# A change to a kernel

A Trainium2 kernel in raw Bass. Each change is traced through the code before it is run; then its result is given, and at the end why.

## The inputs

From the reference program:

~~~python
kernel_name = 'mk_decoder_preln_d1_seqx_r8_eb07d1'
~~~

The reference program's inputs, by name, type and shape:

~~~text
x: float32 [4, 256, 256]
ctx_2048: float32 [4, 512, 256]
mask_1xSxS2_ff0: float32 [1, 256, 512]
L0_attn_W_DKV: float32 [256, 64]
L0_attn_b_DKV: float32 [64]
L0_attn_W_UK: float32 [64, 256]
L0_attn_b_UK: float32 [256]
L0_attn_W_UV: float32 [64, 256]
L0_attn_b_UV: float32 [256]
L0_attn_W_DQ: float32 [256, 64]
L0_attn_b_DQ: float32 [64]
L0_attn_W_UQ: float32 [64, 256]
L0_attn_b_UQ: float32 [256]
L0_attn_W_QR: float32 [64, 64]
L0_attn_b_QR: float32 [64]
L0_attn_W_KR: float32 [256, 64]
L0_attn_b_KR: float32 [64]
L0_xattn_Wq: float32 [256, 2048]
L0_xattn_bq: float32 [2048]
L0_xattn_Wk: float32 [256, 512]
L0_xattn_bk: float32 [512]
L0_xattn_Wv: float32 [256, 512]
L0_xattn_bv: float32 [512]
L0_xattn_Wo: float32 [2048, 256]
L0_xattn_qn_w: float32 [128]
L0_xattn_kn_w: float32 [128]
L0_ffn_gate_w: float32 [15, 256]
L0_ffn_w1: float32 [15, 176, 256]
L0_ffn_w2: float32 [15, 256, 176]
L0_ffn_w3: float32 [15, 176, 256]
L0_ffn_sw1: float32 [176, 256]
L0_ffn_sw2: float32 [256, 176]
L0_ffn_sw3: float32 [176, 256]
~~~

## The kernel

This version passes the check below. Parts that the changes do not touch are left out, as marked.

~~~python
from contextlib import ExitStack
import numpy as np
import concourse.bass as bass
from concourse import mybir
F32 = mybir.dt.float32
F32R = mybir.dt.float32r
ALU = mybir.AluOpType
ACT = mybir.ActivationFunctionType
X = mybir.AxisListType.X
P = 128
B, T, D = 4, 256, 256
NT = B * T // P
TB = T // P
C = D // P
LN_EPS = 1e-5
NH, DC = 16, 64
DH, DR = D // NH, DC // NH
DQ = DH + DR
HW = 64
KS = 3 * DQ
KM = KS + 2
VW = 32
NP = NH // 2
SA_SCALE = float(DQ) ** -0.5
SE, XH, KV, HD = 512, 16, 4, 128
KT_ = SE // P
GR = XH // KV
GW = GR * HD
RMS_EPS = 1e-6
XSCALE = float(HD) ** -0.5
NE, INTER = 15, 176
IH = INTER // 2
EW = 16
XG = 4
NSLOT = (2 * B * T - NE) // P + NE
FINITE_LOW = -3.0e38
def xattn_tasks():
    tasks = {}
    def put(slot, *task):
        tasks.setdefault(slot, []).append(task)
    for b in range(B):
        lead = 8 * (4 * b - 2) if b else -19
        own = 8 * (4 * b - 1) if b else -10
        put(lead + 0, "LNV", b)
        put(lead + 0, "CT", b, 0)
        put(lead + 2, "CT", b, 1)
        put(lead + 2, "LNW", b)
        put(lead + 3, "XT", b)
        for kt in range(KT_):
            put(own - 3 + kt, "KP", b, kt)
            put(own - 1 + kt, "SS", "K", b, kt)
            put(own + 1 + kt, "VP", b, kt)
        put(own + 2, "VE", "K", b)
        put(own + 3, "NW", "K", b)
    for n in range(B * KV):
        own = 8 * (n - 1) if n else -10
        for qt in range(TB):
            put(own - 1 + 2 * qt, "QP", n, qt)
            put(own + 1 + 2 * qt, "SS", "Q", n, qt)
        put(own + 3, "VE", "Q", n)
        put(own + 4, "NW", "Q", n)
        put(own + (4 if n % KV else 5), "KT", n)
        for qt in range(TB):
            put(own + 5 + qt, "QT", n, qt)
        put(own + 6, "VS", n)
    return tasks
EVACUATED = ("CT", "XT", "KP", "VP", "QP", "KT", "QT")
def layer(nc, x, ctx_in, mask, W_DKV, b_DKV, W_UK, b_UK, W_UV, b_UV, W_DQ, b_DQ, W_UQ, b_UQ, W_QR, b_QR,
          W_KR, b_KR, Wq, bq, Wk, bk, Wv, bv, Wo, qn_w, kn_w, gate_wT, w13T, w2T, rope_cs, out):
    es = ExitStack()
    with es:
        def sb(name, shape, dt=F32, stack=es):
            return stack.enter_context(nc.sbuf_tensor(name, shape, dt))
        def sem(name):
            return es.enter_context(nc.semaphore(name))
        ps = [es.enter_context(nc.psum_tensor(f"bank{i}", [P, 512], F32)) for i in range(8)]
        xs = sb("xs", [P, NT, D])
        ident = sb("ident", [P, P])
        OFF_K, OFF_V, OFF_Q, W_COLS = 0, C * KV * HD, 2 * C * KV * HD, 2 * C * KV * HD + C * XH * HD
        Wkvq = [sb(f"Wkvq{i}", [P, W_COLS], F32R) for i in "hl"]
        bias_hl = sb("bias_hl", [98, 2, 512], F32R)
# ... lines 82 to 86 left out
        lnv = sb("lnv", [P, 16])
        r0 = sb("r0", [P, 16])
        nwt = sb("nwt", [P, 16])
        rln = sb("rln", [P, NT])
        upper = sb("upper", [P, P])
        onesf = sb("onesf", [P, P])
        iota_e = sb("iota_e", [P, EW])
        iota_t = sb("iota_t", [P, NT])
        iota_j = sb("iota_j", [P, 32])
        esA = ExitStack()
        es.enter_context(esA)
        w1 = sb("w1", [P, C, 192], F32, esA)
        w2kv = sb("w2kv", [DC, 2 * D], F32, esA)
        w2q = sb("w2q", [P, D + DC], F32, esA)
        b1 = sb("b1", [P, 192], F32, esA)
        b2 = sb("b2", [P, 832], F32, esA)
        cs = sb("cs", [P, TB, 2, 4], F32, esA)
        xn = sb("xn", [P, 2, D], F32, esA)
        xnT = sb("xnT", [P, 2, C, P], F32, esA)
        c1 = sb("c1", [P, 2, 128], F32, esA)
        rr = sb("rr", [P, 3, 2, DC], F32, esA)
        cT = sb("cT", [P, 2, P], F32, esA)
        cat = sb("cat", [P, 2, 2, NH, DQ], F32, esA)
        rp1 = sb("rp1", [P, 2 * NH, DR], F32, esA)
        rp2 = sb("rp2", [P, 2 * NH, DR], F32, esA)
        qks = sb("qks", [P, 2, 2, NH, HW], F32R, esA)
        wraw = sb("wraw", [P, 2, 512], F32, esA)
        braw = sb("braw", [6, 512], F32, esA)
        bsp = [sb(f"bsp{i}", [6, 512], F32R, esA) for i in "hl"]
        qkw = sb("qkw", [P, 2], F32, esA)
        zeros = sb("zeros", [P, D], F32, esA)
        qkT = sb("qkT", [P, 2, NP, B * T], F32R, esA)
        va = sb("va", [P, NT, NH, VW], F32, esA)
        oTs = sb("oTs", [P, 2, 2 * T], F32, esA)
        mneg = sb("mneg", [P, 2, TB, NH], F32, esA)
        msp = sb("msp", [P, TB, 2, 2, NP], F32R, esA)
        mT = sb("mT", [32, 2, T], F32R, esA)
# ... lines 124 to 170 left out
        before = sb("before", [P, NT + 1, EW], F32, esF)
# ... lines 172 to 185 left out
        hT = sb("hT", [IH, 2, 2, P], F32, esF)
        ys = sb("ys", [P, 2, D], F32, esF)
        yg = [sb(f"yg{i}", [P, NT, D], F32, esF) for i in range(2)]
        esF.close()
        xg_dram = nc.dram_tensor("rows_by_slot", (NSLOT * P, D), F32, kind="Internal").ap()
        yg_dram = nc.dram_tensor("results_by_slot", (NSLOT * P, D), F32, kind="Internal").ap()
        ld_small, ld_b, ld_mask, ld_ctx, st_out, mrow = [
            sem(n) for n in ("ld_small", "ld_b", "ld_mask", "ld_ctx", "st_out", "mrow_moved")]
        act_self, dve_self, pool_self = sem("act_self"), sem("dve_self"), sem("pool_self")
        consts = sem("consts_ready")
        w_read, w_split, b_split, qkw_read = sem("w_chunk_read"), sem("w_split"), sem("b_split"), sem("qkw_read")
        var_ready, r0_ready, rln_ready = sem("var_ready"), sem("r0_ready"), sem("rln_ready")
        xn_ready, xnT_ps, xnT_ready, c_ps, c_ready, cT_ps, cT_ready, kvq_ps, cat_ready = [
            sem(n) for n in ("xn_ready", "xnT_ps", "xnT_ready", "c_ps", "c_ready", "cT_ps", "cT_ready",
                             "kvq_ps", "cat_ready")]
        kvq_read = sem("kvq_read")
        hi_ready, lo_ready, qk_ps, qkA, qkD = [sem(n) for n in ("hi_ready", "lo_ready", "qk_ps", "qk_by_act", "qk_by_dve")]
        s1_ps, s1_max, m_hi, m_lo, mT_ps, mT_ready = [
            sem(n) for n in ("s1_ps", "s1_max", "m_hi", "m_lo", "mT_ps", "mT_ready")]
        sT_ps, pTs_ready, o_ps, oTs_ready, o_rows, x1_ready = [
            sem(n) for n in ("sT_ps", "pTs_ready", "o_ps", "oTs_ready", "o_rows", "x1_ready")]
        ld_x = [sem(f"ld_x{i}") for i in range(2)]
        m_ps, ctx_hi, ctx_lo, xT_hi, xT_lo = [sem(n) for n in ("m_ps", "ctx_hi", "ctx_lo", "xT_hi", "xT_lo")]
        bias_placed, wo_high, wo_split, w_high = [sem(n) for n in ("bias_placed", "wo_high", "wo_split", "w_high")]
# ... lines 210 to 217 left out
        ld_e, zeroed, zero_src = [sem(n) for n in ("ld_experts", "xg_zeroed", "zero_src")]
# ... lines 219 to 235 left out
            for g in range(KV):
                chunks.append((OFF_Q + XH * HD * c + GW * g, Wq[rows, g * GW:(g + 1) * GW]))
        wo_chunks = [Wo[i * 2 * P:(i + 1) * 2 * P, :].rearrange("(h p) n -> p h n", p=P) for i in range(XH // 2)]
        def stage_slots():
            return range(NT + 4)
        TURN_BANKS = (5, 6, 7, 2)
        M_LAG, P2_LAG, PV_LAG, TURN_LAG = 17, 24, 2, 3
        UNITS = B * NH
        side = {}
        tasks = xattn_tasks()
        FIRST, LAST = min(tasks), 8 * B * KV + 7
        for s in range(FIRST, LAST):
            for task in tasks.get(s, ()):
# ... lines 249 to 259 left out
        def released(task):
            kind, *a = task
            if kind in ("KP", "QP"):
                return raw_ready, norm_unit[(kind[0], *a)] + 1
            return {"CT": lambda b, c: (ctx_lo, C * b + c + 1), "XT": lambda b: (xT_lo, b + 1),
                    "VP": lambda b, kt: (v_ready, KT_ * b + kt + 1), "KT": lambda n: (kT_lo, n + 1),
                    "QT": lambda n, qt: (qT_lo, TB * n + qt + 1)}[kind](*a)
        def products_of(s):
            return [t for t in tasks.get(s - 1, ()) if t[0] in EVACUATED]
        def other_work(s):
            return [t for t in tasks.get(s, ()) if t[0] not in EVACUATED]
        def side_bank(task):
            return ps[6 + side[task] % 2]
        block = es.enter_context(nc.Block())
        @block.sync
        def _(sp):
            sp.dma_start(xs[:, 0:TB, :], x_dram[:, 0:TB, :]).then_inc(ld_x[0], 16)
            sp.dma_start(xs[:, TB:NT, :], x_dram[:, TB:NT, :]).then_inc(ld_x[1], 16)
            w1_parts = ((0, W_DKV), (DC, W_DQ), (2 * DC, W_KR))
            for off, w in w1_parts:
                sp.dma_start(w1[:, :, off:off + DC], w.rearrange("(c p) n -> p c n", p=P)).then_inc(ld_small, 16)
            for off, v, n in ((0, b_DKV, DC), (DC, b_DQ, DC), (2 * DC, b_KR, DC)):
                sp.dma_start(b1[:, off:off + n], v.rearrange("(a n) -> a n", a=1).to_broadcast([P, n])).then_inc(ld_small, 16)
            sp.dma_start(w2kv[:, 0:D], W_UK).then_inc(ld_small, 16)
            sp.dma_start(w2kv[:, D:2 * D], W_UV).then_inc(ld_small, 16)
            sp.dma_start(w2q[DC:P, 0:D], W_UQ).then_inc(ld_small, 16)
            sp.dma_start(w2q[DC:P, D:D + DC], W_QR).then_inc(ld_small, 16)
            for off, v, n in ((0, b_UK, D), (D, b_UV, D), (2 * D, b_UQ, D), (3 * D, b_QR, DC)):
                sp.dma_start(b2[:, off:off + n], v.rearrange("(a n) -> a n", a=1).to_broadcast([P, n])).then_inc(ld_small, 16)
            sp.dma_start(cs[:], rope_cs).then_inc(ld_small, 16)
            for row, v in ((0, bq), (4, bk), (5, bv)):
                sp.dma_start(braw[row:row + v.shape[0] // 512, :], v.rearrange("(a n) -> a n", n=512)).then_inc(ld_b, 16)
            sp.dma_start(qkw[:, 0:1], qn_w.rearrange("(p a) -> p a", a=1)).then_inc(ld_b, 16)
            sp.dma_start(qkw[:, 1:2], kn_w.rearrange("(p a) -> p a", a=1)).then_inc(ld_b, 16)
            for i, (off, src) in enumerate(chunks):
                if i >= 2:
                    sp.wait_ge(w_split, i - 1)
                if i == 2:
                    sp.wait_ge(b_split, 3)
                    for j in range(6):
                        for part in range(2):
                            row = 32 * (j % 4) + part
                            sp.dma_start(bias_hl[row:row + 1, j // 4, :].bitcast(F32), bsp[part][j:j + 1, :].bitcast(F32)).then_inc(bias_placed, 16)
                sp.dma_start(wraw[:, i % 2, :], src).then_inc(ld_w[i % 2], 16)
            sp.wait_ge(zero_src, 1)
            sp.dma_start(xg_dram.rearrange("(j p) d -> p j d", p=P),
                         zeros[:].unsqueeze(1).to_broadcast([P, NSLOT, D])).then_inc(zeroed, 16)
            sp.wait_ge(s1_ps, 1)
            sp.wait_ge(w_split, len(chunks))
            sp.wait_ge(bias_placed, 16 * 12)
            sp.wait_ge(zeroed, 16)
            for i in range(2):
                sp.dma_start(wraw2[:, i, :].rearrange("p (h n) -> p h n", h=2), wo_chunks[i]).then_inc(ld_wo[i], 16)
            sp.dma_start(craw[:], ctx_in[0].rearrange("(k p) d -> p k d", p=P)).then_inc(ld_ctx, 16)
            sp.dma_start(msk[:], mask.rearrange("a (j p) e -> p (a j) e", p=P)).then_inc(ld_mask, 16)
            for b in range(B):
                if b:
                    sp.wait_ge(mrow, 64 * b)
                sp.wait_ge(mT_ready, b + 1)
                for jj in range(2):
                    for part in range(2):
                        row = jj * 16 + part * 8
                        to = 64 * jj + KS + part
                        sp.dma_start(qkT[to:to + 1, 0, :, b * T:(b + 1) * T].bitcast(F32), mT[row:row + 8, b % 2, :].bitcast(F32)).then_inc(mrow, 16)
            for b in range(1, B):
                sp.wait_ge(m_ps, side[("CT", b - 1, 1)] + 1)
                sp.dma_start(craw[:], ctx_in[b].rearrange("(k p) d -> p k d", p=P)).then_inc(ld_ctx, 16)
            sp.wait_ge(x2_ready, B)
            sp.dma_start(gw[:, :, 0:NE], gate_wT.rearrange("(c p) e -> p c e", p=P)).then_inc(ld_shared, 16)
            sp.dma_start(w13[:, NE, :, :], w13T[NE].rearrange("(c p) n -> p c n", p=P)).then_inc(ld_shared, 16)
            sp.dma_start(w2s[:, NE, :, :], w2T[NE].rearrange("(c p) n -> p c n", p=IH)).then_inc(ld_shared, 16)
            for e in range(0, NE, 5):
                sp.dma_start(w13[:, e:e + 5].rearrange("p e c n -> p (e c) n"),
                             w13T[e:e + 5].rearrange("e (c p) n -> p (e c) n", p=P)).then_inc(ld_e, 16)
                sp.dma_start(w2s[:, e:e + 5].rearrange("p e c n -> p (e c) n"),
                             w2T[e:e + 5].rearrange("e (c p) n -> p (e c) n", p=IH)).then_inc(ld_e, 16)
            xg_rows = xg_dram.rearrange("(j p) d -> p j d", p=P)
            yg_rows = yg_dram.rearrange("(j p) d -> p j d", p=P)
            def load(j, buf):
                sp.dma_start(xg[:, buf:buf + 1, :], xg_rows[:, bass.ds(j, 1), :]).then_inc(xg_ld[buf], 16)
            def store(j, par):
                sp.wait_ge(y_read, j + NT + 1)
                sp.dma_start(yg_rows[:, bass.ds(j, 1), :], ys[:, par:par + 1, :]).then_inc(y_st[par], 16)
# ... lines 343 to 355 left out
            for t in range(NT):
                sp.wait_ge(done, t + 1)
                sp.dma_start(out_dram[:, t, :], xs[:, t, :]).then_inc(st_out, 16)
            sp.wait_ge(st_out, 16 * NT)
        @block.gpsimd
        def _(pool):
            n_self = 0
            def link(ins):
                nonlocal n_self
                n_self += 1
                ins.then_inc(pool_self, 1)
                pool.wait_ge(pool_self, n_self)
            link(pool.memset(ident[:], 0.0))
            link(pool.memset(qks[:].bitcast(F32), 0.0))
            link(pool.memset(va[:], 0.0))
            pool.memset(va[:, :, :, DH:DH + 1], 1.0).then_inc(consts, 1)
            pool.affine_select(out=ident[:], in_=ident[:], compare_op=ALU.not_equal, fill=1.0, base=0,
                               pattern=[[-1, P]], channel_multiplier=1).then_inc(consts, 1)
            pool.memset(qks[:, :, 1, :, KS:KM].bitcast(F32), 1.0).then_inc(consts, 1)
            pool.memset(ones2[:].bitcast(F32), 1.0).then_inc(consts, 1)
            pool.memset(zeros[:], 0.0).then_inc(zero_src, 1)
            pool.memset(onesf[:], 1.0).then_inc(pool_self, 1)
            link(pool.memset(upper[:], 1.0))
            n_self += 1
            pool.wait_ge(pool_self, n_self)
            pool.affine_select(out=upper[:], in_=upper[:], compare_op=ALU.is_gt, fill=0.0, base=0, pattern=[[1, P]],
                               channel_multiplier=-1).then_inc(consts, 1)
            pool.iota(iota_e[:], pattern=[[1, EW]], base=0, channel_multiplier=0,
                      allow_small_or_imprecise_dtypes=True).then_inc(consts, 1)
            pool.iota(iota_t[:], pattern=[[P, NT]], base=0, channel_multiplier=0,
                      allow_small_or_imprecise_dtypes=True).then_inc(consts, 1)
            pool.iota(iota_j[:], pattern=[[1, 32]], base=0, channel_multiplier=0,
                      allow_small_or_imprecise_dtypes=True).then_inc(consts, 1)
            pool.wait_ge(ld_b, 16 * 5)
            link(pool.tensor_tensor(wqk[:], qkw[:, 0:1], qkw[:, 1:2], ALU.mult))
            pool.tensor_scalar(wqk[:], wqk[:], XSCALE, None, ALU.mult).then_inc(b_split, 1)
            pool.tensor_copy(bsp[0][:], braw[:]).then_inc(b_split, 1)
            pool.wait_ge(b_split, 2)
            pool.tensor_tensor(bsp[1][:], braw[:], bsp[0][:].bitcast(F32), ALU.subtract).then_inc(b_split, 1)
            def split_weights(i):
                off, _ = chunks[i]
                pool.wait_ge(w_high, i + 1)
                pool.tensor_tensor(Wkvq[1][:, off:off + 512], wraw[:, i % 2, :], Wkvq[0][:, off:off + 512].bitcast(F32),
                                   ALU.subtract).then_inc(w_split, 1)
# ... lines 400 to 408 left out
            def square(u, raw):
                pool.wait_ge(raw_ready, u + 1)
                if u >= 2:
                    pool.wait_ge(ss_ready, u - 1)
                pool.tensor_tensor(sq[:, u % 2, :], raw, raw, ALU.mult).then_inc(sq_ready, 1)
# ... lines 414 to 417 left out
            for s in range(FIRST, LAST):
                for kind, *a in products_of(s) + other_work(s):
# ... lines 420 to 423 left out
                    if kind == "NW":
# ... lines 425 to 427 left out
                        v = raw[:].rearrange("p k (g d) -> p (k g) d", d=HD)
                        pool.tensor_tensor(v, v, r[:].unsqueeze(2).to_broadcast([P, 4 * tiles, HD]), ALU.mult).then_inc(normed, 1)
                    if kind == "VS":
                        n, = a
# ... lines 432 to 436 left out
                        pool.tensor_tensor(vS[1][:, n % 2], src, vS[0][:, n % 2].bitcast(F32), ALU.subtract).then_inc(v_split, 1)
            pool.wait_ge(zeroed, 16)
            pool.wait_ge(xn3_ready, NT)
            pool.wait_ge(slots_ready, 1)
# ... lines 441 to 444 left out
            for par in range(2):
                pool.wait_ge(y_st[par], 16 * (NSLOT // 2))
            for t in range(NT):
                for k in range(2):
# ... lines 449 to 452 left out
        def _(act):
            n_self = 0
            def link(ins):
                nonlocal n_self
                n_self += 1
                ins.then_inc(act_self, 1)
                act.wait_ge(act_self, n_self)
            def rsqrt_guess(n, ready, at, done):
                act.wait_ge(ready, at)
                link(nc.scalar.activation(lnv[:, 0:n], ve[:, 0:n], ACT.Ln))
                nc.scalar.activation(r0[:, 0:n], lnv[:, 0:n], ACT.Exp, scale=-0.5).then_inc(done, 1)
            act.preload_act_table_set("natural_log_exp_and_others")
            rsqrt_guess(TB, var_ready, 1, r0_ready)
            rsqrt_guess(NT - TB, var_ready, 2, r0_ready)
            for k in stage_slots():
                t = k - 2
                if 0 <= t < NT:
                    act.wait_ge(cT_ps, t + 1)
                    if t >= 2:
                        act.wait_ge(kvq_ps, t - 1)
# ... lines 473 to 480 left out
                if 0 <= t < NT:
# ... lines 482 to 487 left out
                    act.copy(dst[:, 0:NH, DQ:2 * DQ], src[:, 0:NH, :])
                    act.copy(dst[:, NH:2 * NH, 2 * DQ:KS], src[:, NH:2 * NH, :]).then_inc(hi_ready, 1)
                t = k - 4
                if 0 <= t < NT:
                    for g in range(2):
                        act.wait_ge(qk_ps, 4 * t + g + 1)
                        act.copy(qkT[:, 0, 4 * g:4 * g + 4, t * P:(t + 1) * P],
                                 ps[TURN_BANKS[g]][:].rearrange("p (a n) -> p a n", a=4)).then_inc(qkA, 1)
                off, _ = chunks[k]
                act.wait_ge(ld_w[k % 2], 16 * (k // 2 + 1))
                act.copy(Wkvq[0][:, off:off + 512], wraw[:, k % 2, :]).then_inc(w_high, 1)
            for u in range(UNITS + P2_LAG + PV_LAG + 2):
                i = (u - P2_LAG) // 4
                if u % 4 == 0 and 0 <= i < len(wo_chunks):
                    if 1 <= i < len(wo_chunks) - 1:
                        act.wait_ge(wo_split, i)
                        act.dma_start(wraw2[:, (i + 1) % 2, :].rearrange("p (h n) -> p h n", h=2),
                                      wo_chunks[i + 1]).then_inc(ld_wo[(i + 1) % 2], 16)
                    act.wait_ge(ld_wo[i % 2], 16 * (i // 2 + 1))
                    act.copy(WoS[0][:, 2 * i:2 * i + 2, :].rearrange("p h n -> p (h n)"),
                             wraw2[:, i % 2, :]).then_inc(wo_high, 1)
                b = (u - M_LAG + 1) // NH
                if u >= M_LAG - 1 and (u - M_LAG + 1) % NH == 0 and b < B:
                    act.wait_ge(s1_max, NH * (b + 1))
                    if b:
# ... lines 513 to 515 left out
                    if b >= 2:
                        act.wait_ge(mrow, 64 * (b - 1))
                    act.copy(mT[:, b % 2, :], ps[(17 * b + 16) % 2][0:32, 0:T]).then_inc(mT_ready, 1)
                v = u - P2_LAG
# ... lines 520 to 532 left out
            for s in range(FIRST, LAST):
# ... lines 534 to 586 left out
                if 0 <= s < 8 * B * KV:
                    act.wait_ge(S_masked, s + 1)
                    nc.scalar.activation(pb[:, s % 3, :], pb[:, s % 3, :], ACT.Exp, bias=nmax[:, s % 3:s % 3 + 1], scale=-1.0,
                                         accum_out=psm[:, s % 3:s % 3 + 1]).then_inc(exp_done, 1)
                for kind, *a in other_work(s):
                    if kind == "LNV":
                        rsqrt_guess(TB, var_ready, 3 + a[0], r0_ready)
                    if kind == "VE":
                        n = norm_chain[tuple(a)]
                        rsqrt_guess(16 if a[0] == "K" else 8, rk_var, n + 1, rk_r0)
            rsqrt_guess(NT, var_ready, 3 + B, r0_ready)
            for u in range(4):
                act.wait_ge(x3_ps, u + 1)
                act.copy(xn3T[:, u // 2, (u % 2) * 512:(u % 2 + 1) * 512], ps[u][:]).then_inc(x3_T, 1)
            act.wait_ge(lgm_ready, 1)
            nc.scalar.activation(lge[:], lg[:], ACT.Exp).then_inc(lge_ready, 1)
            def silu(i, par):
                act.wait_ge(up_ps, i + 1)
                nc.scalar.activation(sg[:, par, :], ps[2 + par][:, 0:INTER], ACT.Silu).then_inc(sg_ready, 1)
            def turn_rows(j, par):
                act.wait_ge(xg_ps, j + 1)
                act.copy(xgT[:, par].rearrange("p c n -> p (c n)"), ps[par][:, 0:D]).then_inc(xgT_ready, 1)
# ... lines 609 to 616 left out
            with act.Fori(0, NSLOT // 2 - 1) as k:
                for par in range(2):
# ... lines 619 to 621 left out
                    turn_rows(j + 1, par)
            act.wait_ge(hh_ready, NT + NSLOT - 2)
            silu(NT + NSLOT - 1, 1)
        @block.vector
        def _(dve):
            n_self = 0
            def link(ins):
                nonlocal n_self
                n_self += 1
                ins.then_inc(dve_self, 1)
                dve.wait_ge(dve_self, n_self)
            def polish(n, ready, at, r, done):
                dve.wait_ge(ready, at)
                link(dve.tensor_tensor(nwt[:, 0:n], r0[:, 0:n], r0[:, 0:n], ALU.mult))
                link(dve.tensor_tensor(nwt[:, 0:n], nwt[:, 0:n], ve[:, 0:n], ALU.mult))
                link(dve.tensor_scalar(nwt[:, 0:n], nwt[:, 0:n], -0.5, 1.5, ALU.mult, ALU.add))
                dve.tensor_tensor(r, r0[:, 0:n], nwt[:, 0:n], ALU.mult).then_inc(done, 1)
            def row_stats(tiles):
                for i, t in enumerate(tiles):
                    link(dve.bn_stats(stats[:, t % 2, :], xs[:, t, :]))
                    link(dve.bn_aggr(mv[:, t, :], stats[:, t % 2, :]))
                dve.tensor_scalar(ve[:, 0:len(tiles)], mv[:, tiles[0]:tiles[-1] + 1, 1], LN_EPS, None, ALU.add).then_inc(var_ready, 1)
            dve.wait_ge(ld_x[0], 16)
            row_stats(range(TB))
            polish(TB, r0_ready, 1, rln[:, 0:TB], rln_ready)
            dve.wait_ge(ld_x[1], 16)
            row_stats(range(TB, NT))
            polish(NT - TB, r0_ready, 2, rln[:, TB:NT], rln_ready)
            dve.wait_ge(rln_ready, 2)
            for k in stage_slots():
                t = k
                if 0 <= t < NT:
                    if t >= 2:
                        dve.wait_ge(xnT_ps, t - 1)
                    dve.tensor_scalar(xn[:, t % 2, :], xs[:, t, :], mv[:, t, 0:1], rln[:, t:t + 1], ALU.subtract,
                                      ALU.mult).then_inc(xn_ready, 1)
                t = k - 3
                if 0 <= t < NT:
                    dve.wait_ge(kvq_ps, t + 1)
                    if t >= 2:
                        dve.wait_ge(lo_ready, 2 * (t - 1))
                        dve.wait_ge(hi_ready, t - 1)
                    def heads(a):
                        return a.rearrange("p (h d) -> p h d", h=NH)
                    dve.tensor_tensor(cat[:, t % 2, 1, :, 0:DH], heads(ps[3][:, 0:D]), heads(b2[:, 0:D]), ALU.add)
                    if t == 0:
                        dve.wait_ge(consts, 1)
                    dve.tensor_tensor(va[:, t, :, 0:DH], heads(ps[3][:, D:2 * D]), heads(b2[:, D:2 * D]), ALU.add)
                    dve.tensor_tensor(cat[:, t % 2, 0, :, 0:DH], heads(ps[4][:, 0:D]), heads(b2[:, 2 * D:3 * D]), ALU.add)
                    dve.tensor_tensor(rr[:, t % 3, 0, :], ps[4][:, D:D + DC], b2[:, 3 * D:3 * D + DC],
                                      ALU.add).then_inc(kvq_read, 1)
                    dve.wait_ge(kvq_read, t + 1)
                    dve.wait_ge(c_ready, t + 1)
                    rin = rr[:, t % 3].rearrange("p a (h d) -> p (a h) d", d=DR)
                    cos4 = cs[:, t % TB, 0:1, :].to_broadcast([P, 2 * NH, DR])
                    sin4 = cs[:, t % TB, 1:2, :].to_broadcast([P, 2 * NH, DR])
                    dve.tensor_tensor(rp1[:], rin, cos4, ALU.mult)
                    link(dve.tensor_tensor(rp2[:], rin, sin4, ALU.mult))
                    co = cat[:, t % 2].rearrange("p a h d -> p (a h) d")
                    dve.tensor_tensor(co[:, :, DH:DH + 2], rp1[:, :, 0:DR:2], rp1[:, :, 1:DR:2], ALU.subtract)
                    dve.tensor_tensor(co[:, :, DH + 2:DQ], rp2[:, :, 0:DR:2], rp2[:, :, 1:DR:2], ALU.add).then_inc(cat_ready, 1)
                t = k - 1
                if 0 <= t < NT:
                    if t == 0:
                        dve.wait_ge(ld_small, 16 * 15)
                    dve.wait_ge(c_ps, t + 1)
                    if t >= 2:
                        dve.wait_ge(cT_ps, t - 1)
                    dve.tensor_tensor(rr[:, t % 3, 1, :], ps[1][:, 128:192], b1[:, 128:192], ALU.add)
                    dve.tensor_tensor(c1[:, t % 2, :], ps[1][:, 0:128], b1[:, 0:128], ALU.add).then_inc(c_ready, 1)
                t = k - 4
                if 0 <= t < NT:
                    for g in range(2, 4):
                        dve.wait_ge(qk_ps, 4 * t + g + 1)
                        dve.tensor_copy(qkT[:, 1, 4 * (g - 2):4 * (g - 2) + 4, t * P:(t + 1) * P],
                                        ps[TURN_BANKS[g]][:].rearrange("p (a n) -> p a n", a=4)).then_inc(qkD, 1)
            for u in range(UNITS + P2_LAG + PV_LAG + TURN_LAG + 1):
                if u < UNITS:
                    b, h = u // NH, u % NH
                    dve.wait_ge(s1_ps, u + 1)
                    if h == 0 and b >= 2:
                        dve.wait_ge(m_lo, b - 1)
                    dve.tensor_reduce(mneg[:, b % 2, :, h:h + 1], ps[(17 * b + h) % 2][:].rearrange("p (q k) -> p q k", q=TB),
                                      X, ALU.max, negate=True).then_inc(s1_max, 1)
                b = (u - M_LAG + 1) // NH
                if u >= M_LAG - 1 and (u - M_LAG + 1) % NH == 0 and b < B:
                    dve.wait_ge(m_hi, b + 1)
                    dve.tensor_tensor(msp[:, :, :, 1, :], mneg[:, b % 2].rearrange("p q (a j) -> p q j a", j=2),
# ... lines 710 to 721 left out
            dve.wait_ge(w_split, len(chunks))
            dve.wait_ge(bias_placed, 16 * 12)
            for s in range(FIRST, LAST):
                if s >= 5 and s % 2 == 1 and (s - 5) // 2 < B * XH:
# ... lines 726 to 728 left out
                if 0 <= s < 8 * B * KV:
                    dve.wait_ge(S_ps, s + 1)
                    if s == 0:
                        dve.wait_ge(ld_mask, 16)
                    if s >= 3:
                        dve.wait_ge(pT_ps, s - 2)
# ... lines 735 to 766 left out
                if 0 <= s - 2 < 8 * B * KV:
# ... lines 768 to 770 left out
                    dve.tensor_tensor(pT[1][:, (i // 2) % 2, :, cols], ps[2 + i % 2][:].rearrange("p (k n) -> p k n", k=KT_),
                                      pT[0][:, (i // 2) % 2, :, cols].bitcast(F32), ALU.subtract).then_inc(pT_lo, 1)
                if s >= 6 and s % 2 == 0 and (s - 6) // 2 < B * XH and ((s - 6) // 2) % XH == XH - 1:
                    h = (s - 6) // 2
                    b = h // XH
                    dve.wait_ge(wo_ps, h + 1)
                    dve.tensor_tensor(xs[:, TB * b:TB * b + TB, :], ps[5][:].rearrange("p (q d) -> p q d", q=TB),
                                      xs[:, TB * b:TB * b + TB, :], ALU.add).then_inc(x2_ready, 1)
                for kind, *a in other_work(s):
                    if kind == "LNV":
                        row_stats(range(TB * a[0], TB * a[0] + TB))
                    if kind == "LNW":
                        b, = a
                        polish(TB, r0_ready, 3 + b, rln[:, TB * b:TB * b + TB], rln_ready)
                        dve.wait_ge(rln_ready, 3 + b)
                        if b:
                            dve.wait_ge(m_ps, side[("XT", b - 1)] + 1)
                        for q in range(TB):
                            t = TB * b + q
                            dve.tensor_scalar(xnD[:, q, :], xs[:, t, :], mv[:, t, 0:1], rln[:, t:t + 1], ALU.subtract,
                                              ALU.mult).then_inc(xnD_ready, 1)
                    if kind == "SS":
# ... lines 793 to 803 left out
                    if kind == "NW":
                        n = norm_chain[tuple(a)]
                        r = rK if a[0] == "K" else rQ
                        polish(16 if a[0] == "K" else 8, rk_r0, n + 1, r[:], rk_ready)
            dve.wait_ge(x2_ready, B)
            row_stats(range(NT))
            polish(NT, r0_ready, 3 + B, rln[:], rln_ready)
            dve.wait_ge(rln_ready, 3 + B)
            for t in range(NT):
                dve.tensor_scalar(xn3[:, t, :], xs[:, t, :], mv[:, t, 0:1], rln[:, t:t + 1], ALU.subtract,
                                  ALU.mult).then_inc(xn3_ready, 1)
            def by_row(a):
                return a.unsqueeze(2).to_broadcast([P, NT, EW])
            experts = iota_e[:].unsqueeze(1).to_broadcast([P, NT, EW])
            def pick(k):
                link(dve.tensor_reduce(top[k][:], lg[:], X, ALU.max))
                link(dve.tensor_tensor(eq[:], lg[:], by_row(top[k][:]), ALU.is_equal))
                link(dve.scalar_tensor_tensor(eq[:], eq[:], -float(EW), experts, ALU.mult, ALU.add))
                link(dve.tensor_reduce(first_e[:], eq[:], X, ALU.min))
                link(dve.tensor_tensor(oh[k][:], eq[:], by_row(first_e[:]), ALU.is_equal))
            dve.wait_ge(consts, 8)
            link(dve.memset(lg[:, :, NE:EW], FINITE_LOW))
            dve.wait_ge(gate_ps, 1)
# ... lines 827 to 867 left out
            def product(i, par):
                dve.wait_ge(sg_ready, i + 1)
                dve.tensor_tensor(hh[:, par, :], ps[2 + par][:, INTER:2 * INTER], sg[:, par, :], ALU.mult).then_inc(hh_ready, 1)
            def turn_hidden(i, par):
                dve.wait_ge(h_ps, i + 1)
                dve.tensor_copy(hT[:, par].rearrange("p c n -> p (c n)"), ps[4 + par][0:IH, 0:2 * P]).then_inc(hT_ready, 1)
            def add_shared(t):
                dve.wait_ge(y_ps, t + 1)
                dve.tensor_tensor(xs[:, t, :], ps[6 + t % 2][:, 0:D], xs[:, t, :], ALU.add).then_inc(y_read, 1)
            def keep_result(j, par, stored):
                if stored is not None:
                    dve.wait_ge(y_st[par], stored)
                dve.wait_ge(y_ps, j + NT + 1)
                dve.tensor_copy(ys[:, par, :], ps[6 + par][:, 0:D]).then_inc(y_read, 1)
# ... lines 882 to 888 left out
            def two_tiles(k, stored):
                for par in range(2):
                    j = 2 * k + par + 1
                    dve.wait_ge(h_ps, j + (NT - 1))
                    product(j + NT, 1 - par)
                    keep_result(j - 1, par, stored)
                    turn_hidden(j + NT, 1 - par)
# ... lines 896 to 910 left out
        def _(pe):
            def split_product(o, lhs, rhs, first, last):
                for i, (a, b) in enumerate(((0, 0), (0, 1), (1, 0))):
                    ins = pe.matmul(o, lhs[a], rhs[b], start=first and i == 0, stop=last and i == 2, skip_group_check=True)
                return ins
            def add_bias(bank, j):
                rows = slice(32 * (j % 4), 32 * (j % 4) + 2)
                return pe.matmul(bank[:], ones2[rows, :], bias_hl[rows, j // 4, :], start=False, stop=True, skip_group_check=True)
            pe.wait_ge(consts, 4)
            for k in stage_slots():
                t = k - 3
                if 0 <= t < NT:
                    pe.wait_ge(cT_ready, t + 1)
                    if t:
                        pe.wait_ge(kvq_read, t)
                    pe.matmul(ps[3][:], cT[0:DC, t % 2, :], w2kv[:], start=True, stop=True)
                    pe.matmul(ps[4][:, 0:D + DC], cT[DC:P, t % 2, :], w2q[DC:P, :], start=True, stop=True).then_inc(kvq_ps, 1)
                t = k - 1
                if 0 <= t < NT:
                    pe.wait_ge(xnT_ready, t + 1)
                    if t == 0:
                        pe.wait_ge(ld_small, 16 * 15)
                    if t:
                        pe.wait_ge(c_ready, t)
                    for c in range(C):
                        ins = pe.matmul(ps[1][:, 0:192], xnT[:, t % 2, c, :], w1[:, c, :], start=c == 0, stop=c == C - 1)
                    ins.then_inc(c_ps, 1)
                t = k
# ... lines 939 to 946 left out
                if 0 <= t < NT:
                    pe.wait_ge(c_ready, t + 1)
                    if t:
                        pe.wait_ge(cT_ready, t)
                    pe.transpose(ps[0][:, D:D + P], c1[:, t % 2, :], ident[:]).then_inc(cT_ps, 1)
                t = k - 4
                if 0 <= t < NT:
# ... lines 954 to 964 left out
            for u in range(UNITS + P2_LAG + PV_LAG + TURN_LAG):
# ... lines 966 to 986 left out
                if 0 <= v < UNITS:
                    b, h = v // NH, v % NH
                    lo = HW * (h % 2)
                    if h == 0:
                        pe.wait_ge(mrow, 64 * (b + 1))
                    if v >= 2:
                        pe.wait_ge(pTs_ready, v - 1)
# ... lines 994 to 1022 left out
            pe.wait_ge(w_split, len(chunks))
            pe.wait_ge(bias_placed, 16 * 12)
            STEPS = 8 * B * KV
            for s in range(FIRST, LAST):
# ... lines 1027 to 1065 left out
                for task in tasks.get(s, ()):
# ... lines 1067 to 1073 left out
                    if kind == "CT":
                        b, c = a
                        pe.wait_ge(ld_ctx, 16 * (b + 1))
                        for kt in range(KT_):
                            ins = pe.transpose(bank[:, kt * P:(kt + 1) * P], craw[:, kt, c * P:(c + 1) * P], ident[:])
# ... lines 1079 to 1127 left out
            def up(i, par, lhs, e):
                for c in range(C):
                    ins = pe.matmul(ps[2 + par][:, 0:2 * INTER], lhs[c], w13[:, e, c, :], start=c == 0, stop=c == C - 1)
                ins.then_inc(up_ps, 1)
            def turn_hidden(i, par):
                pe.wait_ge(hh_ready, i + 1)
                for c in range(2):
                    ins = pe.transpose(ps[4 + par][0:IH, c * P:(c + 1) * P], hh[:, par, c * IH:(c + 1) * IH], ident[:])
                ins.then_inc(h_ps, 1)
            def down(i, par, e):
                pe.wait_ge(hT_ready, i + 1)
                for c in range(2):
                    ins = pe.matmul(ps[6 + par][:, 0:D], hT[:, par, c, :], w2s[:, e, c, :], start=c == 0, stop=c == 1)
                ins.then_inc(y_ps, 1)
            def turn_rows(j, par, buf, ld):
                pe.wait_ge(xg_ld[buf], ld)
                for c in range(C):
                    ins = pe.transpose(ps[par][:, c * P:(c + 1) * P], xg[:, buf, c * P:(c + 1) * P], ident[:])
                ins.then_inc(xg_ps, 1)
# ... lines 1147 to 1161 left out
            def experts_of(k):
                word = pe.value_load(expi[0:1, bass.ds(k, 1)], min_val=0, max_val=EW ** (XG + 1) - 1)
                return [word // EW ** i % EW for i in range(XG + 1)]
# ... lines 1165 to 1198 left out
_INS = ["x", "ctx_2048", "mask_1xSxS2_ff0"] + ["L0_attn_" + n for n in (
    "W_DKV", "b_DKV", "W_UK", "b_UK", "W_UV", "b_UV", "W_DQ", "b_DQ", "W_UQ", "b_UQ", "W_QR", "b_QR", "W_KR", "b_KR")] + [
    "L0_xattn_" + n for n in ("Wq", "bq", "Wk", "bk", "Wv", "bv", "Wo", "qn_w", "kn_w")]
def rope_table():
    f32 = np.float32
    freqs = f32(10000.0) ** (-(np.arange(0, DR, 2, dtype=f32) / f32(DR)))
    theta = np.arange(T, dtype=f32)[:, None] * freqs[None, :]
    cos, sin = np.cos(theta), np.sin(theta)
    rows = np.stack([np.stack([cos, sin], -1).reshape(T, DR), np.stack([sin, cos], -1).reshape(T, DR)], 1)
    return np.ascontiguousarray(rows.reshape(TB, P, 2, DR).transpose(1, 0, 2, 3).astype(f32))
def kernel(**inputs):
# ... lines 1210 to 1213 left out
    def give(name, a):
        arrays[name] = a
        args.append(nc.dram_tensor(name, a.shape, mybir.dt.from_np(a.dtype), kind="ExternalInput").ap())
# ... lines 1217 to 1220 left out
    w1, w3, w2 = (np.concatenate([f[n], f["s" + n][None]]) for n in ("w1", "w3", "w2"))
# ... lines 1222 to 1224 left out
    args.append(nc.dram_tensor("out_0", (B, T, D), F32, kind="ExternalOutput").ap())
# ... lines 1226 to 1229 left out
~~~

## The check

Each version is built for the chip and then run in the instruction-level simulator with its race detector on. The run must end, and the outputs must be finite and agree with the reference within bounds. A version can fail by a data race, a semaphore race, a deadlock, NaN or inf, wrong values, a read of memory that it has not written, or a refusal by the build. The simulator fills memory that was never written with NaN and refuses most reads of bytes that still belong to an earlier tile.

## Change 1, to the kernel above

~~~diff
--- before.py
+++ after.py
@@ -11,6 +11,7 @@
 B, T, D = 4, 256, 256
 NT = B * T // P
 TB = T // P
+LN1_SETS = NT // TB
 C = D // P
 LN_EPS = 1e-5
 NH, DC = 16, 64
@@ -90,6 +91,7 @@
         rln = sb("rln", [P, NT])
         upper = sb("upper", [P, P])
         onesf = sb("onesf", [P, P])
+        zeros = sb("zeros", [P, D])
         iota_e = sb("iota_e", [P, EW])
         iota_t = sb("iota_t", [P, NT])
         iota_j = sb("iota_j", [P, 32])
@@ -114,7 +116,6 @@
         braw = sb("braw", [6, 512], F32, esA)
         bsp = [sb(f"bsp{i}", [6, 512], F32R, esA) for i in "hl"]
         qkw = sb("qkw", [P, 2], F32, esA)
-        zeros = sb("zeros", [P, D], F32, esA)
         qkT = sb("qkT", [P, 2, NP, B * T], F32R, esA)
         va = sb("va", [P, NT, NH, VW], F32, esA)
         oTs = sb("oTs", [P, 2, 2 * T], F32, esA)
@@ -189,8 +190,8 @@
         esF.close()
         xg_dram = nc.dram_tensor("rows_by_slot", (NSLOT * P, D), F32, kind="Internal").ap()
         yg_dram = nc.dram_tensor("results_by_slot", (NSLOT * P, D), F32, kind="Internal").ap()
-        ld_small, ld_b, ld_mask, ld_ctx, st_out, mrow = [
-            sem(n) for n in ("ld_small", "ld_b", "ld_mask", "ld_ctx", "st_out", "mrow_moved")]
+        ld_small, ld_down, ld_b, ld_mask, ld_ctx, st_out, mrow = [
+            sem(n) for n in ("ld_small", "ld_down", "ld_b", "ld_mask", "ld_ctx", "st_out", "mrow_moved")]
         act_self, dve_self, pool_self = sem("act_self"), sem("dve_self"), sem("pool_self")
         consts = sem("consts_ready")
         w_read, w_split, b_split, qkw_read = sem("w_chunk_read"), sem("w_split"), sem("b_split"), sem("qkw_read")
@@ -239,7 +240,7 @@
         def stage_slots():
             return range(NT + 4)
         TURN_BANKS = (5, 6, 7, 2)
-        M_LAG, P2_LAG, PV_LAG, TURN_LAG = 17, 24, 2, 3
+        M_LAG, P2_LAG, PV_LAG, TURN_LAG = 17, 21, 2, 3
         UNITS = B * NH
         side = {}
         tasks = xattn_tasks()
@@ -274,19 +275,11 @@
         @block.sync
         def _(sp):
             sp.dma_start(xs[:, 0:TB, :], x_dram[:, 0:TB, :]).then_inc(ld_x[0], 16)
+            for off, w in ((0, W_DKV), (DC, W_DQ), (2 * DC, W_KR)):
+                sp.dma_start(w1[:, :, off:off + DC], w.rearrange("(c p) n -> p c n", p=P)).then_inc(ld_down, 16)
+            for off, v, n in ((0, b_DKV, DC), (DC, b_DQ, DC), (2 * DC, b_KR, DC)):
+                sp.dma_start(b1[:, off:off + n], v.rearrange("(a n) -> a n", a=1).to_broadcast([P, n])).then_inc(ld_down, 16)
             sp.dma_start(xs[:, TB:NT, :], x_dram[:, TB:NT, :]).then_inc(ld_x[1], 16)
-            w1_parts = ((0, W_DKV), (DC, W_DQ), (2 * DC, W_KR))
-            for off, w in w1_parts:
-                sp.dma_start(w1[:, :, off:off + DC], w.rearrange("(c p) n -> p c n", p=P)).then_inc(ld_small, 16)
-            for off, v, n in ((0, b_DKV, DC), (DC, b_DQ, DC), (2 * DC, b_KR, DC)):
-                sp.dma_start(b1[:, off:off + n], v.rearrange("(a n) -> a n", a=1).to_broadcast([P, n])).then_inc(ld_small, 16)
-            sp.dma_start(w2kv[:, 0:D], W_UK).then_inc(ld_small, 16)
-            sp.dma_start(w2kv[:, D:2 * D], W_UV).then_inc(ld_small, 16)
-            sp.dma_start(w2q[DC:P, 0:D], W_UQ).then_inc(ld_small, 16)
-            sp.dma_start(w2q[DC:P, D:D + DC], W_QR).then_inc(ld_small, 16)
-            for off, v, n in ((0, b_UK, D), (D, b_UV, D), (2 * D, b_UQ, D), (3 * D, b_QR, DC)):
-                sp.dma_start(b2[:, off:off + n], v.rearrange("(a n) -> a n", a=1).to_broadcast([P, n])).then_inc(ld_small, 16)
-            sp.dma_start(cs[:], rope_cs).then_inc(ld_small, 16)
             for row, v in ((0, bq), (4, bk), (5, bv)):
                 sp.dma_start(braw[row:row + v.shape[0] // 512, :], v.rearrange("(a n) -> a n", n=512)).then_inc(ld_b, 16)
             sp.dma_start(qkw[:, 0:1], qn_w.rearrange("(p a) -> p a", a=1)).then_inc(ld_b, 16)
@@ -294,20 +287,15 @@
             for i, (off, src) in enumerate(chunks):
                 if i >= 2:
                     sp.wait_ge(w_split, i - 1)
-                if i == 2:
-                    sp.wait_ge(b_split, 3)
-                    for j in range(6):
-                        for part in range(2):
-                            row = 32 * (j % 4) + part
-                            sp.dma_start(bias_hl[row:row + 1, j // 4, :].bitcast(F32), bsp[part][j:j + 1, :].bitcast(F32)).then_inc(bias_placed, 16)
                 sp.dma_start(wraw[:, i % 2, :], src).then_inc(ld_w[i % 2], 16)
-            sp.wait_ge(zero_src, 1)
-            sp.dma_start(xg_dram.rearrange("(j p) d -> p j d", p=P),
-                         zeros[:].unsqueeze(1).to_broadcast([P, NSLOT, D])).then_inc(zeroed, 16)
+                sp.wait_ge(b_split, 3)
+                for j in range(6):
+                    for part in range(2):
+                        row = 32 * (j % 4) + part
+                        sp.dma_start(bias_hl[row:row + 1, j // 4, :].bitcast(F32), bsp[part][j:j + 1, :].bitcast(F32)).then_inc(bias_placed, 16)
             sp.wait_ge(s1_ps, 1)
             sp.wait_ge(w_split, len(chunks))
             sp.wait_ge(bias_placed, 16 * 12)
-            sp.wait_ge(zeroed, 16)
             for i in range(2):
                 sp.dma_start(wraw2[:, i, :].rearrange("p (h n) -> p h n", h=2), wo_chunks[i]).then_inc(ld_wo[i], 16)
             sp.dma_start(craw[:], ctx_in[0].rearrange("(k p) d -> p k d", p=P)).then_inc(ld_ctx, 16)
@@ -324,6 +312,10 @@
             for b in range(1, B):
                 sp.wait_ge(m_ps, side[("CT", b - 1, 1)] + 1)
                 sp.dma_start(craw[:], ctx_in[b].rearrange("(k p) d -> p k d", p=P)).then_inc(ld_ctx, 16)
+                if b == 1:
+                    sp.wait_ge(zero_src, 1)
+                    sp.dma_start(xg_dram.rearrange("(j p) d -> p j d", p=P),
+                                 zeros[:].unsqueeze(1).to_broadcast([P, NSLOT, D])).then_inc(zeroed, 16)
             sp.wait_ge(x2_ready, B)
             sp.dma_start(gw[:, :, 0:NE], gate_wT.rearrange("(c p) e -> p c e", p=P)).then_inc(ld_shared, 16)
             sp.dma_start(w13[:, NE, :, :], w13T[NE].rearrange("(c p) n -> p c n", p=P)).then_inc(ld_shared, 16)
@@ -366,12 +358,12 @@
                 ins.then_inc(pool_self, 1)
                 pool.wait_ge(pool_self, n_self)
             link(pool.memset(ident[:], 0.0))
+            pool.affine_select(out=ident[:], in_=ident[:], compare_op=ALU.not_equal, fill=1.0, base=0,
+                               pattern=[[-1, P]], channel_multiplier=1).then_inc(consts, 1)
             link(pool.memset(qks[:].bitcast(F32), 0.0))
+            pool.memset(qks[:, :, 1, :, KS:KM].bitcast(F32), 1.0).then_inc(consts, 1)
             link(pool.memset(va[:], 0.0))
             pool.memset(va[:, :, :, DH:DH + 1], 1.0).then_inc(consts, 1)
-            pool.affine_select(out=ident[:], in_=ident[:], compare_op=ALU.not_equal, fill=1.0, base=0,
-                               pattern=[[-1, P]], channel_multiplier=1).then_inc(consts, 1)
-            pool.memset(qks[:, :, 1, :, KS:KM].bitcast(F32), 1.0).then_inc(consts, 1)
             pool.memset(ones2[:].bitcast(F32), 1.0).then_inc(consts, 1)
             pool.memset(zeros[:], 0.0).then_inc(zero_src, 1)
             pool.memset(onesf[:], 1.0).then_inc(pool_self, 1)
@@ -462,8 +454,14 @@
                 link(nc.scalar.activation(lnv[:, 0:n], ve[:, 0:n], ACT.Ln))
                 nc.scalar.activation(r0[:, 0:n], lnv[:, 0:n], ACT.Exp, scale=-0.5).then_inc(done, 1)
             act.preload_act_table_set("natural_log_exp_and_others")
+            act.dma_start(w2kv[:, 0:D], W_UK).then_inc(ld_small, 16)
+            act.dma_start(w2kv[:, D:2 * D], W_UV).then_inc(ld_small, 16)
+            act.dma_start(w2q[DC:P, 0:D], W_UQ).then_inc(ld_small, 16)
+            act.dma_start(w2q[DC:P, D:D + DC], W_QR).then_inc(ld_small, 16)
+            for off, v, n in ((0, b_UK, D), (D, b_UV, D), (2 * D, b_UQ, D), (3 * D, b_QR, DC)):
+                act.dma_start(b2[:, off:off + n], v.rearrange("(a n) -> a n", a=1).to_broadcast([P, n])).then_inc(ld_small, 16)
+            act.dma_start(cs[:], rope_cs).then_inc(ld_small, 16)
             rsqrt_guess(TB, var_ready, 1, r0_ready)
-            rsqrt_guess(NT - TB, var_ready, 2, r0_ready)
             for k in stage_slots():
                 t = k - 2
                 if 0 <= t < NT:
@@ -496,6 +494,8 @@
                 off, _ = chunks[k]
                 act.wait_ge(ld_w[k % 2], 16 * (k // 2 + 1))
                 act.copy(Wkvq[0][:, off:off + 512], wraw[:, k % 2, :]).then_inc(w_high, 1)
+                if k % TB == 0 and k // TB + 1 < LN1_SETS:
+                    rsqrt_guess(TB, var_ready, k // TB + 2, r0_ready)
             for u in range(UNITS + P2_LAG + PV_LAG + 2):
                 i = (u - P2_LAG) // 4
                 if u % 4 == 0 and 0 <= i < len(wo_chunks):
@@ -590,11 +590,11 @@
                                          accum_out=psm[:, s % 3:s % 3 + 1]).then_inc(exp_done, 1)
                 for kind, *a in other_work(s):
                     if kind == "LNV":
-                        rsqrt_guess(TB, var_ready, 3 + a[0], r0_ready)
+                        rsqrt_guess(TB, var_ready, LN1_SETS + 1 + a[0], r0_ready)
                     if kind == "VE":
                         n = norm_chain[tuple(a)]
                         rsqrt_guess(16 if a[0] == "K" else 8, rk_var, n + 1, rk_r0)
-            rsqrt_guess(NT, var_ready, 3 + B, r0_ready)
+            rsqrt_guess(NT, var_ready, LN1_SETS + 1 + B, r0_ready)
             for u in range(4):
                 act.wait_ge(x3_ps, u + 1)
                 act.copy(xn3T[:, u // 2, (u % 2) * 512:(u % 2 + 1) * 512], ps[u][:]).then_inc(x3_T, 1)
@@ -644,13 +644,10 @@
             dve.wait_ge(ld_x[0], 16)
             row_stats(range(TB))
             polish(TB, r0_ready, 1, rln[:, 0:TB], rln_ready)
-            dve.wait_ge(ld_x[1], 16)
-            row_stats(range(TB, NT))
-            polish(NT - TB, r0_ready, 2, rln[:, TB:NT], rln_ready)
-            dve.wait_ge(rln_ready, 2)
             for k in stage_slots():
                 t = k
                 if 0 <= t < NT:
+                    dve.wait_ge(rln_ready, t // TB + 1)
                     if t >= 2:
                         dve.wait_ge(xnT_ps, t - 1)
                     dve.tensor_scalar(xn[:, t % 2, :], xs[:, t, :], mv[:, t, 0:1], rln[:, t:t + 1], ALU.subtract,
@@ -665,7 +662,8 @@
                         return a.rearrange("p (h d) -> p h d", h=NH)
                     dve.tensor_tensor(cat[:, t % 2, 1, :, 0:DH], heads(ps[3][:, 0:D]), heads(b2[:, 0:D]), ALU.add)
                     if t == 0:
-                        dve.wait_ge(consts, 1)
+                        dve.wait_ge(consts, 4)
+                        dve.wait_ge(ld_small, 16 * 9)
                     dve.tensor_tensor(va[:, t, :, 0:DH], heads(ps[3][:, D:2 * D]), heads(b2[:, D:2 * D]), ALU.add)
                     dve.tensor_tensor(cat[:, t % 2, 0, :, 0:DH], heads(ps[4][:, 0:D]), heads(b2[:, 2 * D:3 * D]), ALU.add)
                     dve.tensor_tensor(rr[:, t % 3, 0, :], ps[4][:, D:D + DC], b2[:, 3 * D:3 * D + DC],
@@ -683,7 +681,7 @@
                 t = k - 1
                 if 0 <= t < NT:
                     if t == 0:
-                        dve.wait_ge(ld_small, 16 * 15)
+                        dve.wait_ge(ld_down, 16 * 6)
                     dve.wait_ge(c_ps, t + 1)
                     if t >= 2:
                         dve.wait_ge(cT_ps, t - 1)
@@ -695,6 +693,12 @@
                         dve.wait_ge(qk_ps, 4 * t + g + 1)
                         dve.tensor_copy(qkT[:, 1, 4 * (g - 2):4 * (g - 2) + 4, t * P:(t + 1) * P],
                                         ps[TURN_BANKS[g]][:].rearrange("p (a n) -> p a n", a=4)).then_inc(qkD, 1)
+                if k % TB == 0 and k // TB + 1 < LN1_SETS:
+                    if k == 0:
+                        dve.wait_ge(ld_x[1], 16)
+                    first = k + TB
+                    row_stats(range(first, first + TB))
+                    polish(TB, r0_ready, k // TB + 2, rln[:, first:first + TB], rln_ready)
             for u in range(UNITS + P2_LAG + PV_LAG + TURN_LAG + 1):
                 if u < UNITS:
                     b, h = u // NH, u % NH
@@ -781,8 +785,8 @@
                         row_stats(range(TB * a[0], TB * a[0] + TB))
                     if kind == "LNW":
                         b, = a
-                        polish(TB, r0_ready, 3 + b, rln[:, TB * b:TB * b + TB], rln_ready)
-                        dve.wait_ge(rln_ready, 3 + b)
+                        polish(TB, r0_ready, LN1_SETS + 1 + b, rln[:, TB * b:TB * b + TB], rln_ready)
+                        dve.wait_ge(rln_ready, LN1_SETS + 1 + b)
                         if b:
                             dve.wait_ge(m_ps, side[("XT", b - 1)] + 1)
                         for q in range(TB):
@@ -807,8 +811,8 @@
                         polish(16 if a[0] == "K" else 8, rk_r0, n + 1, r[:], rk_ready)
             dve.wait_ge(x2_ready, B)
             row_stats(range(NT))
-            polish(NT, r0_ready, 3 + B, rln[:], rln_ready)
-            dve.wait_ge(rln_ready, 3 + B)
+            polish(NT, r0_ready, LN1_SETS + 1 + B, rln[:], rln_ready)
+            dve.wait_ge(rln_ready, LN1_SETS + 1 + B)
             for t in range(NT):
                 dve.tensor_scalar(xn3[:, t, :], xs[:, t, :], mv[:, t, 0:1], rln[:, t:t + 1], ALU.subtract,
                                   ALU.mult).then_inc(xn3_ready, 1)
@@ -916,11 +920,14 @@
             def add_bias(bank, j):
                 rows = slice(32 * (j % 4), 32 * (j % 4) + 2)
                 return pe.matmul(bank[:], ones2[rows, :], bias_hl[rows, j // 4, :], start=False, stop=True, skip_group_check=True)
-            pe.wait_ge(consts, 4)
+            pe.wait_ge(consts, 1)
             for k in stage_slots():
                 t = k - 3
                 if 0 <= t < NT:
                     pe.wait_ge(cT_ready, t + 1)
+                    if t == 0:
+                        pe.wait_ge(ld_small, 16 * 9)
+                        pe.wait_ge(consts, 4)
                     if t:
                         pe.wait_ge(kvq_read, t)
                     pe.matmul(ps[3][:], cT[0:DC, t % 2, :], w2kv[:], start=True, stop=True)
@@ -929,7 +936,7 @@
                 if 0 <= t < NT:
                     pe.wait_ge(xnT_ready, t + 1)
                     if t == 0:
-                        pe.wait_ge(ld_small, 16 * 15)
+                        pe.wait_ge(ld_down, 16 * 6)
                     if t:
                         pe.wait_ge(c_ready, t)
                     for c in range(C):
~~~

### Trace

1. The diff, hunk by hunk.
- New constant `LN1_SETS = NT // TB` = 8 // 2 = 4.
- `zeros` [128, 256] leaves stack `esA` for the outer stack: 1 KiB a partition becomes permanent.
- New semaphore `ld_down`.
- `P2_LAG` goes from 24 to 21.
- Sync queue: w1 and b1 loads move ahead of the second x load and count on `ld_down`; w2kv, w2q, b2 and cs loads leave this queue.
- Sync queue, chunk loop: the test `if i == 2:` goes, and the wait on `b_split` plus the bias_hl copies follow the wraw load. The zero-fill leaves, with `wait_ge(zeroed, 16)`.
- Zero-fill reappears at `b == 1` of the craw loop.
- Pool: ident, qks and va constants reordered; `consts` counts change meaning.
- Scalar: nine loads on `ld_small`; rsqrt guesses move into the stage loop; thresholds become `LN1_SETS + 1 + ...`.
- Vector: the same split of statistics; new waits on `consts`, `ld_small`, `ld_down`, `rln_ready`.
- Tensor: `consts` 1 at the start, `ld_small` and `consts` 4 before the kvq matmuls, `ld_down` before the c matmul.

2. Load counts. `ld_down` gets 3 + 3 = 6 loads, and both waits ask for 16*6. `ld_small` gets 4 + 4 + 1 = 9, and the waits ask for 16*9. Both wait for the total, so no partial fill can satisfy them.

3. Is b2 read too early? At t = 0 Vector runs the `cat[..., 1, :, 0:DH]` add, reading `b2[:, 0:D]`, before its own `dve.wait_ge(ld_small, 16 * 9)`. It has, however, already passed `dve.wait_ge(kvq_ps, t + 1)`. That increment is on a matmul issued after Tensor's `pe.wait_ge(ld_small, 16 * 9)`, so the loads have landed by then. The order is transitive and holds.

4. Constants. The increments now come in the order ident select, qks ones, va ones, ones2. Tensor waits for 1 before transposing with ident, which is the first; the next counted instruction follows `link(pool.memset(qks...))`. Can a later increment come first? Each Q7 core takes Pool instructions in order and an instruction completes only when all eight cores are done, so the ident select finishes before the later ones. Vector's va write waits for 4, which covers the va fill and the ones column. Scalar's wait before its qks writes is in left-out lines, but the visible chain through `cat_ready` follows Vector's wait for 4.

5. Statistics. Set 1 is made before the loop. At k = 0 Vector ends with `row_stats(range(2, 4))`, bringing `var_ready` to 2, and polish waits for `r0_ready` 2. Scalar at k = 0 ends with `rsqrt_guess(TB, var_ready, 2, r0_ready)`. At k = 2 both use 3, at k = 4 both use 4; k = 6 fails `6 // 2 + 1 < 4`. The last set writes rln[:, 6:8], read at t = 6 after `wait_ge(rln_ready, 4)`. The cross-attention sets then use 5 + b and the last 9: 4 + 4 + 1 = 9 increments. Counts agree.
Does Scalar block Vector at k = 0? Its visible wait before the guess is `ld_w[0]` ≥ 16, fed by the Sync queue's first chunk; the loads ahead of it depend on nothing. No cycle shows in printed lines.

6. `P2_LAG` 21. Scalar's first wo chunk has u = 24, i = 0; u = 28 gives 1; u = 52 gives 7. For v = 0, u = 21, and Tensor waits `mrow` ≥ 64, whose source mT is copied at u = 16. For b = 3 it is u = 64 against 69. The producer stays earlier. The bank use between is in left-out lines.

7. Zero-fill. Pool writes zeros, `zero_src` reaches 1, Sync waits for it. The buffer is now outside esA, so later regions cannot overlay it. Pool waits for `zeroed` before the scatter phase. Closed. The full space sum cannot be formed from printed lines; the permanent part grows by 1 KiB.

8. Bias copies. W_COLS = 2*512 + 2*512 + 2*2048 = 6144 columns, so chunks has 6144 / 512 = 12 entries, agreeing with NT + 4 = 12 stages. The new lines `sp.wait_ge(b_split, 3)` and `for j in range(6):` stand at the indentation of `sp.dma_start(wraw[:, i % 2, :], src)`, inside `for i, (off, src)`. They thus run on all 12 trips: 144 copies, and `bias_placed` ends at 2304 instead of 192. Can the first wait hang? `b_split` comes from Pool after `ld_b` 80, whose five loads were issued before the loop, so it passes.

9. Is anything between two trips' copies? Trip 0: wraw slot 0, then 12 copies; j = 0, part = 0 writes `bias_hl[0:1, 0, :]` from `bsp[0][0:1, :]`. Trip 1: `i >= 2` is false, wraw slot 1 is issued, `b_split` is already 3, and the same copy writes `bias_hl[0:1, 0, :]` again. No wait on `bias_placed` stands between them. Trip 2 waits only for `w_split` 1, which is Pool's subtraction and says nothing about these copies. The Trainium skill's DMA page states that two DMAs on one engine or queue are not ordered in their writes and that only the completion semaphore orders them. So two writes to the same SBUF bytes are unordered; that the bytes are equal does not order them.

10. Readers. Tensor's `add_bias` reads bias_hl after `w_split` 12 and `bias_placed` 192. The value 192 is reached with about the first trip's worth of completions, while trip 11's copies need only `w_split` 10 to issue. The wait for 192 alone does not make Tensor's read wait for trip 11's writes. The same wait for 192 asks for one trip's increments out of the 2304, and it is met later: Sync's own wait comes after all trips.

11. Weighing. Loads, constants, statistics and the zero-fill hold on printed lines. The bias copies repeat on every trip, on every schedule; the pair in trips 0 and 1 is met early, before any wait on `bias_placed` is reached. The wait at 192 with 2304 increments ranks second. The values would be equal, so wrong numbers are unlikely to appear first. A data race on bias_hl is expected.

Verdict before the run: it fails with a data race (chance of passing: 4 in 100).

### Result

The version failed with a data race.

~~~text
RaceCondition: Single-core race (core 0)
WRITE(bias_hl) without proper synchronization with prior op WRITE(bias_hl) that updates bias_placed to 16, but this WRITE only waited on bias_placed >= 0. Both are SDMA packets (numbered per (queue, engine) ring, over the whole run, in the order their producers registered them): prior is packets on HWDGE queue of SP (qSPDynamicHW) engines 0,1,2,3,4,5,6,7,8,9,10,11,12,13,14,15 (#14 on engine 0); current is packets on HWDGE queue of SP (qSPDynamicHW) engines 0,1,2,3,4,5,6,7,8,9,10,11,12,13,14,15 (#27 on engine 0): same ring (engine 0), but no packet from #14 up to (not including) #27 carries DMB [cut]
Prior Instruction I-67 :  SP DMACopy wait:S[b_split]>=3 out=[dt.float32@bias_hl_set:[[1024, 1], [32, 16], [1, 32]]] in=[dt.float32@bsph_set:[[512, 1], [32, 16], [1, 32]]] queue=qSPDynamicHW mode=Copy oob_is_err=True cce_op=AluOpType.bypass single_packet=False ant_dge_precooked=False  update:S[bias_placed]+=16
Current Instruction I-81 :  SP DMACopy wait:S[b_split]>=3 out=[dt.float32@bias_hl_set:[[1024, 1], [32, 16], [1, 32]]] in=[dt.float32@bsph_set:[[512, 1], [32, 16], [1, 32]]] queue=qSPDynamicHW mode=Copy oob_is_err=True cce_op=AluOpType.bypass single_packet=False ant_dge_precooked=False  update:S[bias_placed]+=16
~~~

## Trying a fix

Step 9 of the trace found this fault. I-67 and I-81 are its first bias_hl copy in trips 0 and 1; rings #14 and #27 lie 13 apart, twelve copies plus one wraw load. The message is cut after "DMB". One trip must issue the copies.

~~~diff
--- before.py
+++ after.py
@@ -289,9 +289,10 @@
                     sp.wait_ge(w_split, i - 1)
                 sp.dma_start(wraw[:, i % 2, :], src).then_inc(ld_w[i % 2], 16)
-                sp.wait_ge(b_split, 3)
-                for j in range(6):
-                    for part in range(2):
-                        row = 32 * (j % 4) + part
-                        sp.dma_start(bias_hl[row:row + 1, j // 4, :].bitcast(F32), bsp[part][j:j + 1, :].bitcast(F32)).then_inc(bias_placed, 16)
+                if i == 1:
+                    sp.wait_ge(b_split, 3)
+                    for j in range(6):
+                        for part in range(2):
+                            row = 32 * (j % 4) + part
+                            sp.dma_start(bias_hl[row:row + 1, j // 4, :].bitcast(F32), bsp[part][j:j + 1, :].bitcast(F32)).then_inc(bias_placed, 16)
             sp.wait_ge(s1_ps, 1)
             sp.wait_ge(w_split, len(chunks))
~~~

With the guard, twelve copies write twelve different half-rows once, and bias_placed ends at 192, the total every printed reader awaits. Both wraw slots are loading before Sync waits for b_split, which Pool reaches from ld_b alone, so no cycle appears. Space is unchanged. The remaining risk is a fault hidden behind the early race: the new statistics handshake, the constants order, or P2_LAG 21 against bank use in left-out lines. None shows in printed lines, so passing is likely. Chance of passing: 82 in 100.

The patched version passed the check.

The run confirms the cause on the simulator; the patched version was not run on a chip. The patch cures the fault and keeps the copies after the `wraw` load, where the change put them; no other part of the change is given up. The cause's "One trip must issue the copies" is too narrow: a single pass just after the loop, before Sync's `bias_placed` wait, would also write each half-row once. The numbers #14 and #27 in the message are packets on one ring, that of engine 0, and not two rings.

## Why change 1 failed

The rule that decides the case is in the Trainium skill's DMA page: being on one ring does not order two writes; the first one's completion semaphore must be waited on.

In the first kernel `if i == 2:` protected these lines: each half-row was written once, so `bias_placed` at 192 meant that all twelve copies had landed.

On a chip (not run), the reported pair would write equal bytes, since `bsp` is written once in the printed lines, so only the checker objects to that pair.

The trace in hindsight. Step 9 decided it, and step 8 supplied the counts, which recount correctly: 6144 / 512 = 12 chunks, 144 copies, 144 * 16 = 2304.

In the patched version only twelve copies count toward the wait for 192. That version's pass also settles, for the simulator, the doubts on constants, statistics, the zero-fill and `P2_LAG` 21. Steps 4, 6 and 7 rested partly on left-out lines: Scalar's `qks` writes, the bank use, the space total.

To carry over. When DMA copies move into a loop or lose a one-trip guard, count how often each destination is written; where one is written more than once, look for a wait on the earlier copy's completion semaphore before the later copy is issued. Compare the total of increments with the value the waits ask for.
